# A change to a kernel

A Trainium2 kernel in Tile for eight cores. Each change is traced through the code before it is run; then its result is given, and at the end why.

## The reference

~~~python
import numpy as np
import jax
import jax.numpy as jnp
def _softmax(x, axis=-1):
    return jax.nn.softmax(x, axis=axis)
def _gelu(x):
    return jax.nn.gelu(x, approximate=True)
def _silu(x):
    return jax.nn.silu(x)
def _sigmoid(x):
    return jax.nn.sigmoid(x)
def _layernorm(x, axis=-1, eps=1e-05):
    m = jnp.mean(x, axis=axis, keepdims=True)
    v = jnp.var(x, axis=axis, keepdims=True)
    return (x - m) / jnp.sqrt(v + eps)
def _scatter_add(tgt, idx, src, axis=0):
    return tgt.at[idx].add(src)
def _segment_sum(src, seg, n):
    return jax.ops.segment_sum(src, seg, n)
kernel_name = 'mk_macaron_d1_jaxref_r8_6863ba'
def setup_float32(seed: int=0):
    np.random.seed(seed)
    _w = jnp.asarray
    def _L0_attn_setup():
        import jax, jax.numpy as jnp
        import numpy as np
        D_MODEL, H, DK, DV = (128, 16, 64, 64)
        key = jax.random.key(0)
        ks = jax.random.split(key, 9)
        s = lambda fan_in: 1.0 / np.sqrt(fan_in)
        return {'x': jax.random.normal(ks[0], (2, 256, D_MODEL), dtype=jnp.float32), 'Wq': jax.random.uniform(ks[1], (D_MODEL, H * DK), jnp.float32, -s(D_MODEL), s(D_MODEL)), 'bq': jax.random.uniform(ks[2], (H * DK,), jnp.float32, -s(D_MODEL), s(D_MODEL)), 'Wk': jax.random.uniform(ks[3], (D_MODEL, DK), jnp.float32, -s(D_MODEL), s(D_MODEL)), 'bk': jax.random.uniform(ks[4], (DK,), jnp.float32, -s(D_MODEL), s(D_MODEL)), 'Wv': jax.random.uniform(ks[5], (D_MODEL, DV), jnp.float32, -s(D_MODEL), s(D_MODEL)), 'bv': jax.random.uniform(ks[6], (DV,), jnp.float32, -s(D_MODEL), s(D_MODEL)), 'Wo': jax.random.uniform(ks[7], (H * DV, D_MODEL), jnp.float32, -s(H * DV), s(H * DV)), 'bo': jax.random.uniform(ks[8], (D_MODEL,), jnp.float32, -s(H * DV), s(H * DV))}
    _L0_attn_in = _L0_attn_setup()
    def _L0_ffn_setup():
        import jax, jax.numpy as jnp
        import numpy as np
        K = 2
        key = jax.random.key(0)
        ks = jax.random.split(key, 9)
        B, S, D, O, E = (4, 128, 128, 128, 8)
        sc = 0.02
        return {'x': jax.random.normal(ks[0], (B, S, D), dtype=jnp.float32), 'gate_w': jax.random.normal(ks[1], (D, E), dtype=jnp.float32) * sc, 'gate_b': jax.random.normal(ks[2], (E,), dtype=jnp.float32) * sc, 'w1': jax.random.normal(ks[3], (E, D, O), dtype=jnp.float32) * sc, 'b1': jax.random.normal(ks[4], (E, O), dtype=jnp.float32) * sc, 'w2': jax.random.normal(ks[5], (E, O, O), dtype=jnp.float32) * sc, 'b2': jax.random.normal(ks[6], (E, O), dtype=jnp.float32) * sc, 'w3': jax.random.normal(ks[7], (E, O, O), dtype=jnp.float32) * sc, 'b3': jax.random.normal(ks[8], (E, O), dtype=jnp.float32) * sc}
    _L0_ffn_in = _L0_ffn_setup()
    _d = {'L0_attn_x': _L0_attn_in['x'], 'L0_attn_Wq': _L0_attn_in['Wq'], 'L0_attn_bq': _L0_attn_in['bq'], 'L0_attn_Wk': _L0_attn_in['Wk'], 'L0_attn_bk': _L0_attn_in['bk'], 'L0_attn_Wv': _L0_attn_in['Wv'], 'L0_attn_bv': _L0_attn_in['bv'], 'L0_attn_Wo': _L0_attn_in['Wo'], 'L0_attn_bo': _L0_attn_in['bo'], 'L0_ffn_gate_w': _L0_ffn_in['gate_w'], 'L0_ffn_gate_b': _L0_ffn_in['gate_b'], 'L0_ffn_w1': _L0_ffn_in['w1'], 'L0_ffn_b1': _L0_ffn_in['b1'], 'L0_ffn_w2': _L0_ffn_in['w2'], 'L0_ffn_b2': _L0_ffn_in['b2'], 'L0_ffn_w3': _L0_ffn_in['w3'], 'L0_ffn_b3': _L0_ffn_in['b3']}
    _x0 = _d['L0_attn_x']
    _d['L0_attn_x'] = jax.random.normal(jax.random.fold_in(jax.random.key(0), 1), (8, 512, 128), dtype=_x0.dtype)
    del _x0
    return _d
def reference_float32(L0_attn_x, L0_attn_Wq, L0_attn_bq, L0_attn_Wk, L0_attn_bk, L0_attn_Wv, L0_attn_bv, L0_attn_Wo, L0_attn_bo, L0_ffn_gate_w, L0_ffn_gate_b, L0_ffn_w1, L0_ffn_b1, L0_ffn_w2, L0_ffn_b2, L0_ffn_w3, L0_ffn_b3):
    def _L0_attn_ref(x, Wq, bq, Wk, bk, Wv, bv, Wo, bo):
        import jax, jax.numpy as jnp
        import numpy as np
        D_MODEL, H, DK, DV = (128, 16, 64, 64)
        B, S, _ = x.shape
        q = (x @ Wq + bq).reshape(B, S, H, DK)
        k = x @ Wk + bk
        v = x @ Wv + bv
        scores = jnp.einsum('bshd,btd->bhst', q, k) / np.sqrt(DK).astype(x.dtype)
        w = jax.nn.softmax(scores, axis=-1)
        out = jnp.einsum('bhst,btd->bshd', w, v).reshape(B, S, H * DV)
        return out @ Wo + bo
    def _L0_ffn_ref(x, gate_w, gate_b, w1, b1, w2, b2, w3, b3):
        import jax, jax.numpy as jnp
        import numpy as np
        K = 2
        E = gate_w.shape[-1]
        logits = jnp.einsum('bsd,de->bse', x, gate_w) + gate_b
        probs = jax.nn.softmax(logits, axis=1)
        vals, idx = jax.lax.top_k(probs, K)
        h = jax.nn.relu(jnp.einsum('bsd,edo->ebso', x, w1) + b1[:, None, None, :])
        h = jax.nn.relu(jnp.einsum('ebso,eop->ebsp', h, w2) + b2[:, None, None, :])
        y = jax.nn.relu(jnp.einsum('ebso,eop->ebsp', h, w3) + b3[:, None, None, :])
        onehot = jax.nn.one_hot(idx, E, dtype=x.dtype)
        w_tok = jnp.einsum('bske,bsk->bse', onehot, vals)
        ind = onehot.max(axis=2)
        v = jnp.einsum('ebso,bse->eo', y, w_tok)
        out = jnp.einsum('bse,eo->bso', ind, v)
        return out
    x = L0_attn_x
    x = x + 0.5 * _L0_ffn_ref(_layernorm(x, axis=-1), L0_ffn_gate_w, L0_ffn_gate_b, L0_ffn_w1, L0_ffn_b1, L0_ffn_w2, L0_ffn_b2, L0_ffn_w3, L0_ffn_b3)
    x = x + _L0_attn_ref(_layernorm(x, axis=-1), L0_attn_Wq, L0_attn_bq, L0_attn_Wk, L0_attn_bk, L0_attn_Wv, L0_attn_bv, L0_attn_Wo, L0_attn_bo)
    x = x + 0.5 * _L0_ffn_ref(_layernorm(x, axis=-1), L0_ffn_gate_w, L0_ffn_gate_b, L0_ffn_w1, L0_ffn_b1, L0_ffn_w2, L0_ffn_b2, L0_ffn_w3, L0_ffn_b3)
    return x
_drawn_inputs = setup_float32
def setup_float32(seed=0):
    import zlib
    import numpy as np
    out = dict(_drawn_inputs(seed))
    spreads = {}
    factors = {'L0_attn_Wq': 4.941,
     'L0_attn_bq': 8.0,
     'L0_attn_Wk': 5.005,
     'L0_attn_bk': 64.0,
     'L0_attn_Wv': 2.986,
     'L0_attn_bo': 9.178,
     'L0_ffn_gate_b': 64.0,
     'L0_ffn_w1': 8.0,
     'L0_ffn_b1': 8.0,
     'L0_ffn_w2': 8.0,
     'L0_ffn_b2': 8.0,
     'L0_ffn_w3': 4.378,
     'L0_attn_bv': 4.343}
    for name, (base, spread) in spreads.items():
        noise = np.random.default_rng([zlib.crc32(name.encode()), seed]).standard_normal(out[name].shape)
        drawn = base * np.exp(spread * noise) if base else spread * noise
        out[name] = jnp.asarray(drawn.astype(out[name].dtype))
    for name, factor in factors.items():
        out[name] = (out[name] * factor).astype(out[name].dtype)
    return out
def setup_inputs():
    return {k: jnp.asarray(v).astype(jnp.bfloat16) for k, v in setup_float32(0).items()}
def reference(**inputs):
    out = reference_float32(**{k: v.astype(jnp.float32) for k, v in inputs.items()})
    return jax.tree.map(lambda v: v.astype(jnp.bfloat16), out)
~~~

## The kernel

This version passes the check below.

~~~python
from concourse import bass, mybir
ACT = mybir.ActivationFunctionType
ALU = mybir.AluOpType
AX = mybir.AxisListType
ENG = mybir.EngineType
F32 = mybir.dt.float32
BF = mybir.dt.bfloat16
F16 = mybir.dt.float16
ALL = [list(range(8))]
def input_shard_spec():
    return {"L0_attn_x": (("core_a", "core_b", "hbm"), None, None)}
def kernel(tc, ins, outs):
    nc = tc.nc
    out = outs[0]
    I = ins
    with tc.sbuf_pool(name="const", bufs=1) as cst, tc.sbuf_pool(name="work", bufs=1) as wk, tc.sbuf_pool(name="rot", bufs=2) as rot:
        ve = {n: cst.tile([128 if n == "a" else 64, 128], BF, name=f"ve{n}") for n in "ac"}
        xall = cst.tile([128, 8, 512], BF, name="xall")
        iall = cst.tile([64, 8, 512], BF, name="iall")
        nc.scalar.preload_act_table_set("natural_log_exp_and_others")
        with tc.collective(replica_groups=ALL, shared_outs=[ve["a"][:], ve["c"][:], xall[:], iall[:]], sems=4) as cc, \
                tc.manual_schedule(engines={ENG.PE, ENG.Activation, ENG.DVE, ENG.Pool}):
            body(tc, nc, I, out, cst, wk, rot, cc, ve, xall, iall)
def body(tc, nc, I, out, cst, wk, rot, cc, ve, xall, iall):
    sem = dict(zip("acxi", cc.sems))
    x = cst.tile([128, 4, 128], BF, name="x")
    nc.sync.dma_start(x[:], I["L0_attn_x"].rearrange("b (p j) d -> p (b j) d", j=4))
    rows = cst.tile([128, 128], BF, name="rows")
    nc.vector.memset(rows[:], 0.0)
    w1 = cst.tile([128, 8, 128], BF, name="w1")
    w2 = cst.tile([128, 8, 128], BF, name="w2")
    w3 = cst.tile([128, 8, 128], BF, name="w3")
    gw = cst.tile([128, 8], BF, name="gw")
    nb3 = cst.tile([128, 8, 128], BF, name="nb3")
    b3r = cst.tile([8, 128], BF, name="b3r")
    bvp = cst.tile([128, 64], BF, name="bvp")
    bop = cst.tile([128, 128], BF, name="bop")
    wk2 = cst.tile([128, 2, 64], BF, name="wk2")
    wv = cst.tile([128, 64], BF, name="wv")
    wq = cst.tile([128, 1024], BF, name="wq")
    wo = cst.tile([128, 8, 128], BF, name="wo")
    nc.sync.dma_start(rows[0:8, :], I["L0_ffn_b1"][:, :])
    nc.sync.dma_start(rows[8:16, :], I["L0_ffn_b2"][:, :])
    nc.sync.dma_start(w1[:], I["L0_ffn_w1"].rearrange("e d o -> d e o"))
    nc.sync.dma_start(rows[16:24, :], I["L0_attn_bq"].rearrange("(r c) -> r c", c=128))
    nc.sync.dma_start(rows[24:32, :], I["L0_ffn_b3"][:, :])
    nc.sync.dma_start(gw[:], I["L0_ffn_gate_w"][:, :])
    nc.sync.dma_start(w2[:], I["L0_ffn_w2"].rearrange("e d o -> d e o"))
    nc.sync.dma_start(nb3[:].rearrange("p e o -> p (e o)"), I["L0_ffn_b3"].rearrange("(a e) o -> a (e o)", a=1).to_broadcast([128, 1024]))
    nc.sync.dma_start(w3[:], I["L0_ffn_w3"].rearrange("e d o -> d e o"))
    nc.sync.dma_start(b3r[:], I["L0_ffn_b3"][:, :])
    nc.sync.dma_start(wk2[:, 0, :], I["L0_attn_Wk"][:, :])
    nc.sync.dma_start(wk2[:, 1, :], I["L0_attn_Wk"][:, :])
    nc.sync.dma_start(wv[:], I["L0_attn_Wv"][:, :])
    nc.sync.dma_start(wq[:], I["L0_attn_Wq"][:, :])
    nc.sync.dma_start(wo[:], I["L0_attn_Wo"].rearrange("(c p) o -> p c o", p=128))
    warm = cst.tile([128, 512], BF, name="warm")
    nc.vector.memset(warm[:], 0.0)
    eps = cst.tile([128, 1], F32, name="eps")
    nc.vector.memset(eps[:], 1e-5)
    mhalf = cst.tile([128, 1], F32, name="mhalf")
    nc.gpsimd.memset(mhalf[:], -0.5)
    onec = cst.tile([128, 1], BF, name="onec")
    nc.vector.memset(onec[:], 1.0)
    id32 = cst.tile([128, 128], F32, name="id32")
    nc.gpsimd.memset(id32[:], 1.0)
    nc.gpsimd.affine_select(out=id32[:], in_=id32[:], compare_op=ALU.is_equal, fill=0.0, base=0, pattern=[[-1, 128]], channel_multiplier=1)
    row0 = cst.tile([128, 128], BF, name="row0")
    nc.gpsimd.memset(row0[:], 0.0)
    nc.gpsimd.memset(row0[0:1, :], 1.0)
    nc.gpsimd.memset(bvp[:], 0.0)
    nc.gpsimd.memset(bop[:], 0.0)
    nc.sync.dma_start(bvp[0:1, :], I["L0_attn_bv"].rearrange("(a e) -> a e", a=1))
    nc.sync.dma_start(bop[0:1, :], I["L0_attn_bo"].rearrange("(a e) -> a e", a=1))
    id16 = cst.tile([128, 128], F16, name="id16")
    nc.vector.tensor_copy(id16[:], id32[:])
    idb = cst.tile([128, 128], BF, name="idb")
    nc.vector.tensor_copy(idb[:], id32[:])
    kT = wk.tile([128, 512], F16, name="kT")
    va = wk.tile([128, 4, 65], F16, name="va")
    nc.vector.memset(va[:, :, 64:65], 1.0)
    biasT = cst.tile([128, 24], F32, name="biasT")
    one32 = cst.tile([128, 128], F32, name="one32")
    nc.gpsimd.memset(one32[:], 1.0)
    idm = cst.tile([8, 2, 8], F32, name="idm")
    nc.gpsimd.memset(idm[:], 0.0)
    nc.gpsimd.tensor_copy(idm[:, 0, 0:7], id32[0:8, 0:7])
    nc.gpsimd.tensor_copy(idm[:, 1, 0:6], id32[0:8, 0:6])
    b3f = cst.tile([8, 128], F32, name="b3f")
    class LN:
        def __init__(s, nm):
            s.st = wk.tile([128, 4, 6], F32, name=f"st{nm}")
            s.mv = wk.tile([128, 4, 2], F32, name=f"mv{nm}")
            s.rs = wk.tile([128, 4], F32, name=f"rstd{nm}")
            s.nm = wk.tile([128, 4], F32, name=f"nmean{nm}")
        def bst(s, src, j):
            nc.vector.bn_stats(s.st[:, j, :], src)
        def bag(s, j):
            nc.vector.bn_aggr(s.mv[:, j, :], s.st[:, j, :])
        def stats(s, src, j):
            s.bst(src, j)
            s.bag(j)
        def rstd(s, lo, hi):
            js = slice(lo, hi)
            nc.scalar.activation(s.rs[:, js], s.mv[:, js, 1], ACT.Ln, bias=eps[:])
            nc.scalar.activation(s.rs[:, js], s.rs[:, js], ACT.Exp, scale=-0.5)
        def rstd_pool(s, lo, hi):
            nc.vector.tensor_scalar(s.rs[:, lo:hi], s.mv[:, lo:hi, 1], 1e-5, None, ALU.add)
            nc.gpsimd.tensor_tensor(s.rs[:, lo:hi], s.rs[:, lo:hi], mhalf[:].to_broadcast([128, hi - lo]), ALU.pow)
        def negm(s, lo, hi, eng=nc.vector):
            eng.tensor_scalar(s.nm[:, lo:hi], s.mv[:, lo:hi, 0], -1.0, None, ALU.mult)
        def norm(s, dst, src, j):
            nc.vector.tensor_scalar(dst, src, s.mv[:, j, 0:1], s.rs[:, j:j + 1], ALU.subtract, ALU.mult)
        def norm_pool(s, dst, src, j):
            nc.gpsimd.tensor_scalar(dst, src, s.nm[:, j:j + 1], s.rs[:, j:j + 1], ALU.add, ALU.mult)
    xn = wk.tile([128, 4, 128], F32, name="xn")
    hi = wk.tile([128, 4, 128], F16, name="hi")
    lo = wk.tile([128, 4, 128], F16, name="lo")
    hT = wk.tile([128, 512], F16, name="hT")
    lT = wk.tile([128, 512], F16, name="lT")
    h1 = wk.tile([128, 8, 512], BF, name="h1")
    h2 = wk.tile([128, 8, 512], BF, name="h2")
    y = wk.tile([128, 8, 512], BF, name="y")
    iTs = {n: wk.tile([128 if n == "a" else 64, 512], BF, name=f"iT{n}") for n in "ac"}
    def dummies(t, k, n=512):
        for _ in range(k):
            nc.tensor.matmul(t[:, 0:n], warm[:, 0:128], warm[:, 0:n], start=True, stop=True)
    def ffn(nm, pa, pb):
        iT = iTs[nm]
        R = 16 if nm == "a" else 8
        vp = pa.tile([128, 8], F32, name="vp")
        G = {}
        shifted = set(range(8))
        def layer12(e, layer, eng):
            ps = pb.tile([128, 512], F32, name="psa" if eng == "a" else "psd", bufs=3 if eng == "a" else 2)
            w, s_, dst = (w1, None, h1) if layer == 0 else (w2, h1, h2)
            nc.tensor.matmul(ps[:], w[:, e, :], hT[:] if layer == 0 else s_[:, e, :], start=True, stop=True)
            b = biasT[:, layer * 8 + e:layer * 8 + e + 1]
            if eng == "a":
                nc.scalar.activation(dst[:, e, :], ps[:], ACT.Relu, bias=b)
            else:
                nc.vector.tensor_scalar(dst[:, e, :], ps[:], b, 0.0, ALU.add, ALU.max)
        def layer3(e, eng="v"):
            if eng == "a":
                ps = pb.tile([128, 4, 128], F32, name="psa", bufs=3)
                nc.tensor.matmul(ps[:], idb[:, 24 + e:25 + e].to_broadcast([128, 128]), rows[:].unsqueeze(1).to_broadcast([128, 4, 128]), start=True, stop=True)
                for j in range(4):
                    nc.tensor.matmul(ps[:, j, :], h2[:, e, j * 128:(j + 1) * 128], w3[:, e, :], start=False, stop=True, skip_group_check=True)
                nc.scalar.activation(y[:, e, :].rearrange("p (j o) -> p j o", j=4), ps[:], ACT.Relu)
                shifted.discard(e)
                return
            ps = pb.tile([128, 4, 128], F32, name="psd", bufs=2)
            for j in range(4):
                nc.tensor.matmul(ps[:, j, :], h2[:, e, j * 128:(j + 1) * 128], w3[:, e, :], start=True, stop=True)
            nc.vector.scalar_tensor_tensor(y[:, e, :].rearrange("p (j o) -> p j o", j=4), nb3[:, e, :].unsqueeze(1).to_broadcast([128, 4, 128]), -1.0, ps[:], ALU.mult, ALU.max)
        def vmm(e):
            for j in range(4):
                nc.tensor.matmul(vp[:, e:e + 1], y[:, e, j * 128:(j + 1) * 128], G["wh"][:, j, e:e + 1], start=(e == 0 and j == 0), stop=True, skip_group_check=True)
        def gate1():
            nc.gpsimd.tensor_tensor(lo[:], xn[:], hi[:], ALU.subtract)
        def gate2(cp=nc.vector.tensor_copy):
            tp2 = pa.tile([128, 512], F16, name="tp")
            for j in range(4):
                nc.tensor.transpose(tp2[:, j * 128:(j + 1) * 128], lo[:, j, :], id16[:])
            cp(lT[:], tp2[:])
        def logits():
            pt = pa.tile([128, 4, 8], F32, name="lg")
            for j in range(4):
                nc.tensor.matmul(pt[:, j, :], hT[:, j * 128:(j + 1) * 128], gw[:], start=j == 0, stop=True, skip_group_check=True)
            for j in range(4):
                nc.tensor.matmul(pt[:, j, :], lT[:, j * 128:(j + 1) * 128], gw[:], start=False, stop=True, skip_group_check=True)
            mx = wk.tile([128, 8], F32, name="mx")
            nc.vector.tensor_reduce(mx[:], pt[:].rearrange("p j e -> p e j"), axis=AX.X, op=ALU.max)
            G["pt"], G["mx"] = pt, mx
        def gmax():
            mt = pa.tile([8, 128], F32, name="tp")
            nc.tensor.transpose(mt[:], G["mx"][:], id32[:])
            nmx = wk.tile([8, 1], F32, name="nmx")
            nc.vector.tensor_reduce(nmx[:], mt[:], axis=AX.X, op=ALU.max, negate=True)
            dg = wk.tile([8, 8], F32, name="dg")
            nc.vector.tensor_scalar(dg[:], id32[0:8, 0:8], nmx[:], None, ALU.mult)
            G["dg"] = dg
        def gexp():
            pt = G["pt"]
            nc.tensor.matmul(pt[:], one32[0:8, :], G["dg"][:].unsqueeze(1).to_broadcast([8, 4, 8]), start=False, stop=True, skip_group_check=True)
            pu = wk.tile([128, 4, 8], F32, name="pu")
            nc.scalar.activation(pu[:], pt[:], ACT.Exp)
            G["pu"] = pu
        def gsum0():
            pj = wk.tile([128, 8], F32, name="pj")
            nc.vector.tensor_reduce(pj[:], G["pu"][:].rearrange("p j e -> p e j"), axis=AX.X, op=ALU.add)
            G["pj"] = pj
        def gsum():
            sp = pa.tile([128, 8], F32, name="tp")
            nc.tensor.matmul(sp[:], one32[:], G["pj"][:], start=True, stop=True)
            rs = wk.tile([128, 8], F32, name="rsum")
            nc.vector.reciprocal(rs[:], sp[:])
            pe = wk.tile([128, 4, 8], F32, name="pe")
            nc.vector.tensor_tensor(pe[:], G["pu"][:], rs[:].unsqueeze(1).to_broadcast([128, 4, 8]), ALU.mult)
            G["pe"] = pe
        def gate4b():
            pe = G["pe"]
            t8 = wk.tile([128, 4, 8], F32, name="t8")
            for j in range(4):
                nc.vector.max(t8[:, j, :], pe[:, j, :])
            ind = wk.tile([128, 4, 8], BF, name="ind")
            nc.vector.tensor_tensor(ind[:], pe[:], t8[:, :, 1:2].to_broadcast([128, 4, 8]), ALU.is_ge)
            wh = wk.tile([128, 4, 8], BF, name="wh")
            nc.vector.scalar_tensor_tensor(wh[:], pe[:], 0.5, ind[:], ALU.mult, ALU.mult)
            indr = wk.tile([128, 4, R, 8], BF, name="indr")
            for j in range(4):
                nc.gpsimd.tensor_copy(indr[:, j], ind[:, j, :].unsqueeze(1).to_broadcast([128, R, 8]))
            G["indr"], G["wh"] = indr, wh
        def gate5():
            ip = pa.tile([8 * R, 512], BF, name="tp")
            for j in range(4):
                nc.tensor.transpose(ip[:, j * 128:(j + 1) * 128], G["indr"][:, j].rearrange("p a b -> p (a b)"), idb[:])
            nc.vector.tensor_copy(iT[:], ip[:])
            if nm == "c":
                cc.remote_dma_broadcast_einops(iall[:], iT[:], remote_sem=sem["i"], repeat="R p f -> S p R f")
        def wsum0():
            wsp = pa.tile([8, 1], F32, name="tp")
            for j in range(4):
                nc.tensor.matmul(wsp[:], G["wh"][:, j, :], onec[:], start=j == 0, stop=j == 3)
            dw = wk.tile([8, 8], F32, name="dw")
            nc.vector.tensor_scalar(dw[:], idm[:, nm == "c"], wsp[:], None, ALU.mult)
            G["dw"] = dw
        def wsum():
            nc.tensor.matmul(vp[:], b3f[:], G["dw"][:], start=False, stop=True, skip_group_check=True)
        A, B, C = (lambda e, g="a": layer12(e, 0, g)), (lambda e, g="a": layer12(e, 1, g)), layer3
        if nm == "a":
            gate1()
            A(0), A(1, "v"), A(2), B(0)
            gate2()
            A(3, "v"), B(1), A(4)
            nc.gpsimd.tensor_copy(b3f[:], b3r[:])
            logits()
            B(2), C(0)
            gmax()
            A(5), C(1), B(3)
            gexp()
            A(6)
            gsum0()
            C(2), B(4)
            gsum()
            gate4b()
            A(7), C(3), B(5), C(4), B(6), B(7)
            wsum0()
            C(5), C(7, "a"), C(6)
            vmm(0), vmm(1), vmm(2), vmm(3), vmm(4)
            wsum()
            pd = pa.tile([128, 512], F32, name="lg")
            dummies(pd, 2)
            vmm(5), vmm(7), vmm(6)
            assert shifted == set(range(7))
        else:
            B(0)
            logits()
            B(1)
            gmax()
            B(2), C(0)
            gexp()
            B(3)
            gsum0()
            C(1)
            gsum()
            B(4), C(2)
            gate4b()
            B(5), C(3), B(6), B(7), C(4)
            wsum0()
            C(6, "a"), C(5), C(7, "a")
            gate5()
            vmm(0), vmm(1), vmm(2), vmm(3), vmm(4), vmm(6)
            wsum()
            vmm(5), vmm(7)
            pd = None
            assert shifted == set(range(6))
        vs = wk.tile([128, 8], F32, name="vs")
        nc.vector.tensor_copy(vs[:], vp[:])
        if pd is not None:
            dummies(pd, 2)
        vt = pa.tile([8, 128], F32, name="tp")
        nc.tensor.transpose(vt[:], vs[:], id32[:])
        vh = wk.tile([8, 128], BF, name=f"vh{nm}")
        vl = wk.tile([8, 128], BF, name="vl") if nm == "a" else None
        pat = "R p f -> S (R p) f"
        nc.vector.tensor_copy(vh[:], vt[:])
        i1 = cc.remote_dma_broadcast_einops(ve[nm][0:64, :], vh[:], remote_sem=sem[nm], repeat=pat)
        if nm == "a":
            nc.vector.tensor_tensor(vl[:], vt[:], vh[:], ALU.subtract)
            i1 += cc.remote_dma_broadcast_einops(ve[nm][64:128, :], vl[:], remote_sem=sem[nm], repeat=pat)
            gate5()
        return i1
    with tc.psum_pool(name="pa1", bufs=1, reuse_waits="tile") as pa, tc.psum_pool(name="pb1", bufs=4, reuse_waits="tile") as pb:
        wps = pa.tile([128, 512], F32, name="vp")
        dummies(wps, 9)
        bt = pa.tile([128, 24], BF, name="lg")
        L = LN("a")
        L.bst(x[:, 0, :], 0)
        L.bst(x[:, 1, :], 1)
        L.bag(0)
        L.bst(x[:, 2, :], 2)
        L.bag(1)
        L.rstd(0, 2)
        L.bst(x[:, 3, :], 3)
        L.bag(2)
        L.negm(0, 2, nc.gpsimd)
        L.bag(3)
        L.rstd(2, 4)
        L.negm(2, 4, nc.gpsimd)
        tps = [pb.tile([128, 256], F16, name="psa", bufs=3) for _ in range(2)]
        for j in range(4):
            L.norm(hi[:, j, :], x[:, j, :], j)
            L.norm_pool(xn[:, j, :], x[:, j, :], j)
            nc.tensor.transpose(tps[j // 2][:, (j % 2) * 128:(j % 2) * 128 + 128], hi[:, j, :], id16[:])
            if j == 1:
                nc.scalar.copy(hT[:, 0:256], tps[0][:])
        nc.tensor.transpose(bt[:], rows[0:24, :], idb[0:24, 0:24])
        nc.vector.tensor_copy(hT[:, 256:512], tps[1][:])
        nc.vector.tensor_copy(biasT[:], bt[:])
        dummies(wps, 2)
        inc_a = ffn("a", pa, pb)
        dummies(pa.tile([128, 512], F32, name="lg"), 4)
    LC = LN("c")
    x1 = wk.tile([128, 4, 128], F32, name="x1")
    x2 = wk.tile([128, 4, 128], F32, name="x2")
    with tc.psum_pool(name="pav", bufs=1, reuse_waits="tile") as pav, tc.psum_pool(name="psc", bufs=3, reuse_waits="tile") as psc, \
            tc.psum_pool(name="pm", bufs=1, reuse_waits="tile") as pm:
        acc = pav.tile([128, 4, 128], F32, name="av")
        accf = acc[:].rearrange("p a b -> p (a b)")
        nc.tensor.matmul(accf, idb[:], x[:].rearrange("p a b -> p (a b)"), start=True, stop=True)
        cc.wait_inc(sem["a"], inc_a, acquire=[ve["a"][:]])
        for j in range(4):
            nc.tensor.matmul(acc[:, j, :], iTs["a"][:, j * 128:(j + 1) * 128], ve["a"][:], start=False, stop=True, skip_group_check=True)
        L = LN("b")
        xa = wk.tile([128, 4, 128], F16, name="xa")
        xaT = wk.tile([128, 512], F16, name="xaT")
        steps = [(j, g) for j in range(4) for g in range(2)]
        n = len(steps)
        rcall = wk.tile([128, 16, 4], F32, name="rcall")
        qTs, wts, avs, ons, oTs = {}, {}, {}, {}, {}
        def qproj(i):
            j, g = steps[i]
            qp = pm.tile([128, 4, 128], F32, name="m")
            for u in range(4):
                pr = g * 4 + u
                nc.tensor.matmul(qp[:, u, :], wq[:, pr * 128:(pr + 1) * 128], xaT[:, j * 128:(j + 1) * 128], start=True, stop=True)
            qT = rot.tile([128, 4, 128], F16, name="qT")
            nc.vector.tensor_tensor(qT[:], qp[:], biasT[:, 16 + g * 4:20 + g * 4].unsqueeze(2).to_broadcast([128, 4, 128]), ALU.add)
            qTs[i] = [qT]
        def qproj0(qb):
            qps = (pm.tile([128, 2, 128], F32, name="m")[:], qb)
            for h in range(2):
                nc.tensor.matmul(qps[h], rows[:], idb[:, 16 + 2 * h:18 + 2 * h].unsqueeze(2).to_broadcast([128, 2, 128]), start=True, stop=True)
            yield
            for u in range(4):
                nc.tensor.matmul(qps[u // 2][:, u % 2, :], wq[:, u * 128:(u + 1) * 128], xaT[:, 0:128], start=False, stop=True, skip_group_check=True)
            qTs[0] = [wk.tile([128, 2, 128], F16, name=f"qT0{h}") for h in range(2)]
            nc.vector.tensor_copy(qTs[0][0][:], qps[0])
            nc.scalar.copy(qTs[0][1][:], qps[1])
            yield
        def scores(i, c, sc=None):
            if c == 0:
                wts[i] = rot.tile([128, 4, 2, 4, 128], BF, name="wt_att")
            if sc is None:
                sc = psc.tile([128, 2, 512], F32, name="sc")
            for ab in range(2):
                pr_ = slice(ab * 64, ab * 64 + 64)
                w = 512 // len(qTs[i])
                for h, qT in enumerate(qTs[i]):
                    nc.tensor.matmul(sc[:, ab, h * w:(h + 1) * w], kT[pr_, c * 128:(c + 1) * 128], qT[pr_].rearrange("p a b -> p (a b)"), start=True, stop=True)
            nc.scalar.activation(wts[i][:, c].rearrange("p a h s -> p (a h s)"), sc[:].rearrange("p a s -> p (a s)"), ACT.Exp, scale=0.125)
        def av_mm(i, ab):
            avs[i, ab] = av = pav.tile([128, 4, 65], F32, name="av")
            for u in range(4):
                for c in range(4):
                    nc.tensor.matmul(av[:, u, :], wts[i][:, c, ab, u, :], va[:, c, :], start=c == 0, stop=c == 3)
        def av_part(i, ab, cs):
            av = avs[i, ab]
            for c in cs:
                for u in range(4):
                    nc.tensor.matmul(av[:, u, :], wts[i][:, c, ab, u, :], va[:, c, :], start=c == 0 and u == 0, stop=True, skip_group_check=True)
        def norm(i, ab):
            if ab == 0:
                ons[i] = rot.tile([128, 4, 2, 64], F16, name="on")
            av = avs[i, ab]
            rc = rcall[:, i * 2 + ab, :]
            nc.vector.reciprocal(rc, av[:, :, 64])
            nc.vector.tensor_tensor(ons[i][:, :, ab, :], av[:, :, 0:64], rc.unsqueeze(2).to_broadcast([128, 4, 64]), ALU.mult)
        def otr(i, ot):
            for u in range(4):
                nc.tensor.transpose(ot[:, u, :], ons[i][:, u].rearrange("p a d -> p (a d)"), id16[:])
            oT = rot.tile([128, 4, 128], F16, name="oT")
            nc.vector.tensor_copy(oT[:], ot[:])
            oTs[i] = oT
        def womm(i, wp, first=True):
            g = steps[i][1]
            for u in range(4):
                nc.tensor.matmul(wp[:], oTs[i][:, u, :], wo[:, g * 4 + u, :], start=first and u == 0, stop=True, skip_group_check=True)
        def addx(i, wp, r):
            j = steps[i][0]
            nc.vector.tensor_tensor(x2[:, j, :], wp[:], r[:, j, :], ALU.add)
        mt16 = lambda: pm.tile([128, 4, 128], F16, name="m")
        mt32 = lambda: pm.tile([128, 128], F32, name="m")
        wk2f = wk2[:].rearrange("p a b -> p (a b)")
        kps = psc.tile([128, 2, 512], F32, name="sc")[:, 0]
        dma_ = psc.tile([128, 2, 512], F32, name="sc")
        dm = psc.tile([128, 2, 512], F32, name="sc")
        def tile_in(j, eng):
            tpa = dma_[:, j, 0:64].bitcast(F16)
            nc.tensor.transpose(tpa, xa[:, j, :], id16[:])
            eng(xaT[:, j * 128:(j + 1) * 128], tpa)
        def kproj(j0, j1, eng):
            kp = kps[:, j0 * 128:j1 * 128]
            nc.tensor.matmul(kp, wk2f, xaT[:, j0 * 128:j1 * 128], start=True, stop=True)
            eng(kT[:, j0 * 128:j1 * 128], kp)
        def vproj():
            vps = pm.tile([128, 4, 64], F32, name="m")
            nc.tensor.matmul(vps[:], row0[:], bvp[:].unsqueeze(1).to_broadcast([128, 4, 64]), start=True, stop=True)
            for c in range(4):
                nc.tensor.matmul(vps[:, c, :], xaT[:, c * 128:(c + 1) * 128], wv[:], start=False, stop=True, skip_group_check=True)
            nc.vector.tensor_copy(va[:, :, 0:64], vps[:])
        q0 = qproj0(dm[:, 1, 0:256].rearrange("p (a b) -> p a b", a=2))
        next(q0)
        dummies(dm[:, 0, :], 4)
        ca, cv = nc.scalar.copy, nc.vector.tensor_copy
        L.stats(acc[:, 0, :], 0)
        L.rstd(0, 1)
        L.bst(acc[:, 1, :], 1)
        L.bst(acc[:, 2, :], 2)
        L.bag(1)
        L.bst(acc[:, 3, :], 3)
        L.bag(2)
        L.norm(xa[:, 0, :], acc[:, 0, :], 0)
        L.bag(3)
        L.rstd(1, 4)
        tile_in(0, cv)
        L.norm(xa[:, 1, :], acc[:, 1, :], 1)
        dummies(dm[:, 0, :], 1)
        kproj(0, 1, ca)
        next(q0)
        L.norm(xa[:, 2, :], acc[:, 2, :], 2)
        tile_in(1, ca)
        L.norm(xa[:, 3, :], acc[:, 3, :], 3)
        kproj(1, 2, ca)
        scores(0, 0, dma_)
        tpb = pm.tile([128, 256], F16, name="m")
        for j in (2, 3):
            nc.tensor.transpose(tpb[:, j * 128 - 256:j * 128 - 128], xa[:, j, :], id16[:])
        cv(xaT[:, 256:512], tpb[:])
        scores(0, 1, dm)
        kproj(2, 4, cv)
        qproj(1)
        scores(0, 2)
        scores(0, 3)
        nc.tensor.matmul(accf, row0[:], bop[:].unsqueeze(1).to_broadcast([128, 4, 128]), start=False, stop=True, skip_group_check=True)
        nc.vector.tensor_copy(x1[:], acc[:])
        vproj()
        def wo_add(i):
            wp = mt32()
            womm(i, wp)
            j, g = steps[i]
            addx(i, wp, x2 if g else x1)
            if g:
                LC.stats(x2[:, j, :], j)
        for i in range(1, n):
            scores(i, 0)
            scores(i, 1)
            if i >= 3:
                wo_add(i - 3)
            if i + 2 == n:
                LC.negm(0, 2)
                LC.rstd_pool(0, 2)
            av_mm(i - 1, 0)
            norm(i - 1, 0)
            if i + 1 < n:
                qproj(i + 1)
            else:
                otr(i - 2, mt16())
            if i + 2 == n:
                for j in range(2):
                    LC.norm(hi[:, j, :], x2[:, j, :], j)
                    LC.norm_pool(xn[:, j, :], x2[:, j, :], j)
            scores(i, 2)
            if i + 1 == n:
                wo_add(i - 2)
                LC.negm(2, 3)
                LC.rstd_pool(2, 3)
            scores(i, 3)
            av_mm(i - 1, 1)
            norm(i - 1, 1)
            if i >= 2 and i + 1 < n:
                otr(i - 2, mt16())
        i = n - 1
        t1 = psc.tile([128, 2, 512], F32, name="sc")
        for ab in range(2):
            avs[i, ab] = t1[:, ab, 0:260].rearrange("p (u d) -> p u d", u=4)
        for ab in range(2):
            av_part(i, ab, (0, 1, 2))
        t2 = psc.tile([128, 2, 512], F32, name="sc")
        tp = t2[:, 0, 0:256].bitcast(F16)
        fps_ = t2[0:1, 1, 0:64]
        wp3 = t1[:, 1, 300:428]
        for j in range(2):
            nc.tensor.transpose(tp[:, j * 128:(j + 1) * 128], hi[:, j, :], id16[:])
        for ab in range(2):
            av_part(i, ab, (3,))
        LC.norm(hi[:, 2, :], x2[:, 2, :], 2)
        LC.norm_pool(xn[:, 2, :], x2[:, 2, :], 2)
        nc.gpsimd.tensor_tensor(lo[:, 0:3], xn[:, 0:3], hi[:, 0:3], ALU.subtract)
        ot = mt16()
        for u in range(4):
            nc.tensor.transpose(ot[:, u, :], ons[i - 1][:, u].rearrange("p a d -> p (a d)"), id16[:])
        oTs[i - 1] = rot.tile([128, 4, 128], F16, name="oT")
        nc.scalar.copy(oTs[i - 1][:], ot[:])
        nc.tensor.transpose(tp[:, 256:384], hi[:, 2, :], id16[:])
        nc.scalar.copy(hT[:, 0:384], tp[:, 0:384])
        lb = [pav.tile([128, 384], F32, name="av"), psc.tile([128, 384], F32, name="sc")]
        def early(e, ps, eng="a", dmy=0):
            ps = ps[:]
            for _ in range(dmy):
                nc.tensor.matmul(ps, warm[:, 0:128], warm[:, 0:384], start=True, stop=True)
            nc.tensor.matmul(ps, w1[:, e, :], hT[:, 0:384], start=True, stop=True)
            if eng == "a":
                nc.scalar.activation(h1[:, e, 0:384], ps, ACT.Relu, bias=biasT[:, e:e + 1])
            else:
                nc.vector.tensor_scalar(h1[:, e, 0:384], ps, biasT[:, e:e + 1], 0.0, ALU.add, ALU.max)
        ons[i] = rot.tile([128, 4, 2, 64], F16, name="on")
        rc = rcall[:, i * 2:i * 2 + 2, :]
        av2 = t1[:, :, 0:260].rearrange("p a (u d) -> p a u d", u=4)
        nc.vector.reciprocal(rc, av2[:, :, :, 64])
        nc.vector.tensor_tensor(ons[i][:].rearrange("p u a d -> p a u d"), av2[:, :, :, 0:64], rc.unsqueeze(3).to_broadcast([128, 2, 4, 64]), ALU.mult)
        okt = wk.tile([128, 64], F32, name="okt")
        okb = wk.tile([128, 64], BF, name="okb")
        okd = wk.tile([1, 64], F32, name="okd")
        flag = wk.tile([1, 1], F32, name="flag")
        rcf = rcall[:].rearrange("p a b -> p (a b)")
        nc.vector.tensor_scalar(okt[:], rcf, 1e30, None, ALU.is_le)
        nc.vector.scalar_tensor_tensor(okb[:], rcf, 1e-26, okt[:], ALU.is_ge, ALU.mult)
        dummies(lb[0], 1, 384)
        otr(i, mt16())
        womm(i - 1, wp3)
        early(0, lb[0])
        early(1, lb[1])
        nc.tensor.matmul(fps_, onec[:], okb[:], start=True, stop=True)
        nc.scalar.activation(okd[:], fps_, ACT.Copy, accum_out=flag[:])
        womm(i, wp3, False)
        early(2, lb[0])
        addx(i, wp3, x1)
        LC.stats(x2[:, 3, :], 3)
        LC.negm(3, 4)
        LC.rstd_pool(3, 4)
        early(3, lb[1], dmy=1)
        all_ok = 0x46000000
        fv = nc.values_load(flag[0:1, 0:1].bitcast(mybir.dt.int32), min_val=0, max_val=all_ok)
        with tc.If(fv != all_ok):
            qf = wk.tile([128, 128], F16, name="qf")
            bqs = wk.tile([128, 1], F32, name="bqs")
            nm = wk.tile([128, 1], F32, name="nm")
            wf = wk.tile([128, 512], BF, name="wf")
            wT = wk.tile([128, 4, 128], BF, name="wT")
            rf = wk.tile([128, 1], F32, name="rf")
            sg = t1[:, 0, :]
            wtp = t1[:, 1, 0:256].bitcast(BF)
            xt = wk.tile([128, 128], F16, name="xt")
            xr = wk.tile([128, 1, 128], F32, name="xr")
            wqs = wk.tile([128, 128], BF, name="wqs")
            wos = wk.tile([128, 128], BF, name="wos")
            onf = wk.tile([128, 2, 64], F16, name="onf")
            oTf = wk.tile([128, 128], F16, name="oTf")
            with tc.For_i(0, 4, 1) as jr:
                nc.vector.tensor_copy(xt[:], xaT[:, bass.ds(jr * 128, 128)])
                nc.vector.tensor_copy(xr[:], x1[:, bass.ds(jr, 1), :])
                with tc.For_i(0, 8, 1) as pr:
                    nc.vector.tensor_copy(wqs[:], wq[:, bass.ds(pr * 128, 128)])
                    nc.vector.tensor_copy(wos[:].rearrange("p (a b) -> p a b", a=1), wo[:, bass.ds(pr, 1), :])
                    nc.vector.tensor_copy(bqs[:], biasT[:, bass.ds(pr + 16, 1)])
                    qp = pm.tile([128, 128], F32, name="m")
                    nc.tensor.matmul(qp[:], wqs[:], xt[:], start=True, stop=True)
                    nc.vector.tensor_scalar(qf[:], qp[:], bqs[:], None, ALU.add)
                    for ab in range(2):
                        pr_ = slice(ab * 64, ab * 64 + 64)
                        nc.tensor.matmul(sg, qf[pr_, :], kT[pr_, :], start=True, stop=True)
                        nc.vector.tensor_reduce(nm[:], sg, axis=AX.X, op=ALU.max, negate=True)
                        nc.vector.tensor_scalar(nm[:], nm[:], 0.125, None, ALU.mult)
                        nc.scalar.activation(wf[:], sg, ACT.Exp, bias=nm[:], scale=0.125)
                        for c in range(4):
                            nc.tensor.transpose(wtp[:, c * 128:(c + 1) * 128], wf[:, c * 128:(c + 1) * 128], idb[:])
                        nc.vector.tensor_copy(wT[:].rearrange("p a b -> p (a b)"), wtp)
                        avf = t2[:, 0, 0:65]
                        for c in range(4):
                            nc.tensor.matmul(avf, wT[:, c, :], va[:, c, :], start=c == 0, stop=c == 3)
                        nc.vector.reciprocal(rf[:], avf[:, 64:65])
                        nc.vector.tensor_scalar(onf[:, ab, :], avf[:, 0:64], rf[:], None, ALU.mult)
                    ot = pm.tile([128, 128], F16, name="m")
                    nc.tensor.transpose(ot[:], onf[:].rearrange("p a d -> p (a d)"), id16[:])
                    nc.vector.tensor_copy(oTf[:], ot[:])
                    wp = mt32()
                    nc.tensor.matmul(wp[:], oTf[:], wos[:], start=True, stop=True)
                    nc.vector.tensor_tensor(xr[:, 0, :], wp[:], xr[:, 0, :], ALU.add)
                nc.vector.tensor_copy(x2[:, bass.ds(jr, 1), :], xr[:])
            for j in range(4):
                LC.stats(x2[:, j, :], j)
            LC.negm(0, 4)
            LC.rstd_pool(0, 4)
            for j in range(3):
                LC.norm(hi[:, j, :], x2[:, j, :], j)
                LC.norm_pool(xn[:, j, :], x2[:, j, :], j)
            nc.gpsimd.tensor_tensor(lo[:, 0:3], xn[:, 0:3], hi[:, 0:3], ALU.subtract)
            for j in range(3):
                nc.tensor.transpose(wtp[:, j * 128:(j + 1) * 128].bitcast(F16), hi[:, j, :], id16[:])
            nc.vector.tensor_copy(hT[:, 0:384], wtp[:, 0:384].bitcast(F16))
            for e in range(4):
                early(e, lb[e % 2])
        LC.norm(hi[:, 3, :], x2[:, 3, :], 3)
        LC.norm_pool(xn[:, 3, :], x2[:, 3, :], 3)
        nc.gpsimd.tensor_tensor(lo[:, 3], xn[:, 3], hi[:, 3], ALU.subtract)
        t1 = psc.tile([128, 4, 128], F32, name="sc")
        t2 = psc.tile([128, 2, 512], F32, name="sc")
        l3 = (t2[:, 0, :].rearrange("p (a b) -> p a b", a=4), t1[:])
        tp3 = t2[:, 1, 0:64].bitcast(F16)
        early(4, pm.tile([128, 384], F32, name="m"))
        nc.tensor.transpose(tp3, hi[:, 3, :], id16[:])
        nc.vector.tensor_copy(hT[:, 384:512], tp3)
        for h in range(2):
            nc.tensor.matmul(l3[h], rows[:], idb[:, 4 * h:4 * h + 4].unsqueeze(2).to_broadcast([128, 4, 128]), start=True, stop=True)
        early(5, lb[0])
        early(6, lb[1], "v")
        for e in range(8):
            nc.tensor.matmul(l3[e // 4][:, e % 4, :], w1[:, e, :], hT[:, 384:512], start=False, stop=True, skip_group_check=True)
        nc.scalar.activation(h1[:, 0:4, 384:512], l3[0], ACT.Relu)
        nc.scalar.activation(h1[:, 4:8, 384:512], l3[1], ACT.Relu)
        lot = pav.tile([128, 512], F16, name="av")
        for j in range(4):
            nc.tensor.transpose(lot[:, j * 128:(j + 1) * 128], lo[:, j, :], id16[:])
        nc.vector.tensor_copy(lT[:], lot[:])
        early(7, pm.tile([128, 384], F32, name="m"), "v")
    with tc.psum_pool(name="pa2", bufs=1, reuse_waits="tile") as pa, tc.psum_pool(name="pb2", bufs=4, reuse_waits="tile") as pb:
        xs = wk.tile([128, 512], BF, name="xs")
        nc.gpsimd.tensor_copy(xs[:], x2[:].rearrange("p a b -> p (a b)"))
        cc.remote_dma_broadcast_einops(xall[:], xs[:], remote_sem=sem["x"], repeat="R p f -> S p R f")
        inc_c = ffn("c", pa, pb)
    ob = wk.tile([128, 8, 512], BF, name="ob")
    ov = out.rearrange("b (p j) d -> p b (j d)", j=4)
    with tc.psum_pool(name="pf", bufs=1, reuse_waits="tile") as pf:
        cc.wait_inc(sem["x"], 16, acquire=[xall[:]])
        cc.wait_inc(sem["i"], 16, acquire=[iall[:]])
        cc.wait_inc(sem["c"], inc_c, acquire=[ve["c"][:]])
        fps = [pf.tile([128, 4, 128], F32, name=f"fp{b}") for b in range(8)]
        for b in range(8):
            nc.tensor.matmul(fps[b][:].rearrange("p a b -> p (a b)"), idb[:], xall[:, b, :], start=True, stop=True)
        for b in range(8):
            fp = fps[b]
            for j in range(4):
                nc.tensor.matmul(fp[:, j, :], iall[:, b, j * 128:(j + 1) * 128], ve["c"][:], start=False, stop=True, skip_group_check=True)
            src = fp[:].rearrange("p a b -> p (a b)")
            if b % 2 == 0:
                nc.scalar.copy(ob[:, b, :], src)
            else:
                nc.vector.tensor_copy(ob[:, b, :], src)
            nc.sync.dma_start(ov[:, b, :], ob[:, b, :])
~~~

## The check

Each version is built for the chip and then run in the instruction-level simulator with its race detector on. The run must end, and the outputs must be finite and agree with the reference within bounds. A version can fail by a data race, a semaphore race, a deadlock, NaN or inf, wrong values, a read of memory that it has not written, or a refusal by the build. The simulator fills memory that was never written with NaN and refuses most reads of bytes that still belong to an earlier tile. Tile gives a tile its slot at its first write; tiles of one tag take their slots in the order in which the code first writes them, while other ready work may be reordered; a deadlock over slots is found when the kernel is built. The race detector takes semaphore waits and drains, with what follows from them, as order. Queue order serves between TensorE's matmuls and transposes, except in the row-tile case below; on another engine it does not order a compute instruction's write after an earlier compute instruction's read, whatever the distance. It also counts as data races, when nothing orders them, two engines on one PSUM bank and 32-partition quadrant, reads included; two matmuls from different row tiles of one tiling mode into one bank and quadrant; and two Pool instructions in which different Q7 cores both read or both write the same 16 partitions, the cores being counted from each operand's start partition. A wait on an engine's compute instruction covers its earlier compute instructions. Most reads of SBUF or PSUM bytes last written under another tensor's name are refused, padding included.

## Change 1, to the kernel above

~~~diff
--- before.py
+++ after.py
@@ -482,75 +482,95 @@
                     LC.norm(hi[:, j, :], x2[:, j, :], j)
                     LC.norm_pool(xn[:, j, :], x2[:, j, :], j)
             scores(i, 2)
-            if i + 1 == n:
-                wo_add(i - 2)
-                LC.negm(2, 3)
-                LC.rstd_pool(2, 3)
             scores(i, 3)
             av_mm(i - 1, 1)
             norm(i - 1, 1)
-            if i >= 2 and i + 1 < n:
+            if i + 1 == n:
+                wo_add(i - 2)
+                LC.negm(2, 3, nc.gpsimd)
+                LC.rstd_pool(2, 3)
+            elif i >= 2:
                 otr(i - 2, mt16())
         i = n - 1
         t1 = psc.tile([128, 2, 512], F32, name="sc")
         for ab in range(2):
             avs[i, ab] = t1[:, ab, 0:260].rearrange("p (u d) -> p u d", u=4)
-        for ab in range(2):
-            av_part(i, ab, (0, 1, 2))
-        t2 = psc.tile([128, 2, 512], F32, name="sc")
-        tp = t2[:, 0, 0:256].bitcast(F16)
-        fps_ = t2[0:1, 1, 0:64]
-        wp3 = t1[:, 1, 300:428]
+            av_part(i, ab, (0, 1))
+        tp = pm.tile([128, 256], F16, name="m")
         for j in range(2):
             nc.tensor.transpose(tp[:, j * 128:(j + 1) * 128], hi[:, j, :], id16[:])
+        nc.vector.tensor_copy(hT[:, 0:256], tp[:])
         for ab in range(2):
-            av_part(i, ab, (3,))
-        LC.norm(hi[:, 2, :], x2[:, 2, :], 2)
-        LC.norm_pool(xn[:, 2, :], x2[:, 2, :], 2)
-        nc.gpsimd.tensor_tensor(lo[:, 0:3], xn[:, 0:3], hi[:, 0:3], ALU.subtract)
+            av_part(i, ab, (2,))
         ot = mt16()
         for u in range(4):
             nc.tensor.transpose(ot[:, u, :], ons[i - 1][:, u].rearrange("p a d -> p (a d)"), id16[:])
         oTs[i - 1] = rot.tile([128, 4, 128], F16, name="oT")
         nc.scalar.copy(oTs[i - 1][:], ot[:])
-        nc.tensor.transpose(tp[:, 256:384], hi[:, 2, :], id16[:])
-        nc.scalar.copy(hT[:, 0:384], tp[:, 0:384])
-        lb = [pav.tile([128, 384], F32, name="av"), psc.tile([128, 384], F32, name="sc")]
-        def early(e, ps, eng="a", dmy=0):
-            ps = ps[:]
-            for _ in range(dmy):
-                nc.tensor.matmul(ps, warm[:, 0:128], warm[:, 0:384], start=True, stop=True)
-            nc.tensor.matmul(ps, w1[:, e, :], hT[:, 0:384], start=True, stop=True)
-            if eng == "a":
-                nc.scalar.activation(h1[:, e, 0:384], ps, ACT.Relu, bias=biasT[:, e:e + 1])
-            else:
-                nc.vector.tensor_scalar(h1[:, e, 0:384], ps, biasT[:, e:e + 1], 0.0, ALU.add, ALU.max)
-        ons[i] = rot.tile([128, 4, 2, 64], F16, name="on")
+        def bias1(dst, e0, ne, t):
+            nc.tensor.matmul(dst, rows[:], idb[:, e0:e0 + ne].unsqueeze(2).to_broadcast([128, ne, t]), start=True, stop=True)
+        t2 = psc.tile([128, 2, 512], F32, name="sc")
+        t2v = t2[:].rearrange("p a (e t) -> p (a e) t", t=256)
+        for e in range(4):
+            nc.tensor.matmul(t2v[:, e, :], w1[:, e, :], hT[:, 0:256], start=True, stop=True)
+        for ab in range(2):
+            av_part(i, ab, (3,))
+        for e in range(4):
+            nc.scalar.activation(h1[:, e, 0:256], t2v[:, e, :], ACT.Relu, bias=biasT[:, e:e + 1])
         rc = rcall[:, i * 2:i * 2 + 2, :]
         av2 = t1[:, :, 0:260].rearrange("p a (u d) -> p a u d", u=4)
         nc.vector.reciprocal(rc, av2[:, :, :, 64])
-        nc.vector.tensor_tensor(ons[i][:].rearrange("p u a d -> p a u d"), av2[:, :, :, 0:64], rc.unsqueeze(3).to_broadcast([128, 2, 4, 64]), ALU.mult)
+        onh = [wk.tile([128, 2, 2, 64], F16, name=f"onh{h}") for h in range(2)]
+        for h in range(2):
+            us = slice(2 * h, 2 * h + 2)
+            nc.vector.tensor_tensor(onh[h][:].rearrange("p u a d -> p a u d"), av2[:, :, us, 0:64], rc[:, :, us].unsqueeze(3).to_broadcast([128, 2, 2, 64]), ALU.mult)
         okt = wk.tile([128, 64], F32, name="okt")
         okb = wk.tile([128, 64], BF, name="okb")
         okd = wk.tile([1, 64], F32, name="okd")
         flag = wk.tile([1, 1], F32, name="flag")
         rcf = rcall[:].rearrange("p a b -> p (a b)")
         nc.vector.tensor_scalar(okt[:], rcf, 1e30, None, ALU.is_le)
-        nc.vector.scalar_tensor_tensor(okb[:], rcf, 1e-26, okt[:], ALU.is_ge, ALU.mult)
-        dummies(lb[0], 1, 384)
-        otr(i, mt16())
+        LC.norm_pool(xn[:, 2, :], x2[:, 2, :], 2)
+        nc.gpsimd.tensor_tensor(lo[:, 0:2], xn[:, 0:2], hi[:, 0:2], ALU.subtract)
+        wp3 = pav.tile([128, 128], F32, name="av")
         womm(i - 1, wp3)
-        early(0, lb[0])
-        early(1, lb[1])
+        t3 = psc.tile([128, 2, 512], F32, name="sc")
+        t3v = t3[:].rearrange("p a (e t) -> p (a e) t", t=256)
+        for h in range(2):
+            bias1(t3v[:, 2 * h:2 * h + 2, :], 4 + 2 * h, 2, 256)
+        for e in range(4):
+            nc.tensor.matmul(t3v[:, e, :], w1[:, 4 + e, :], hT[:, 0:256], start=False, stop=True, skip_group_check=True)
+        oth = (pm.tile([128, 2, 128], F16, name="m")[:], t1[:, 0, 0:128].bitcast(F16).rearrange("p (a b) -> p a b", a=2))
+        oTh = [wk.tile([128, 2, 128], F16, name=f"oTh{h}") for h in range(2)]
+        for h in range(2):
+            for u in range(2):
+                nc.tensor.transpose(oth[h][:, u, :], onh[h][:, u].rearrange("p a d -> p (a d)"), id16[:])
+            nc.vector.tensor_copy(oTh[h][:], oth[h])
+            if h == 0:
+                nc.vector.scalar_tensor_tensor(okb[:], rcf, 1e-26, okt[:], ALU.is_ge, ALU.mult)
+        nc.scalar.activation(h1[:, 4:8, 0:256], t3v, ACT.Relu)
+        g = steps[i][1]
+        for u in range(4):
+            nc.tensor.matmul(wp3[:], oTh[u // 2][:, u % 2, :], wo[:, g * 4 + u, :], start=False, stop=True, skip_group_check=True)
+        fps_ = t1[0:1, 1, 0:64]
         nc.tensor.matmul(fps_, onec[:], okb[:], start=True, stop=True)
         nc.scalar.activation(okd[:], fps_, ACT.Copy, accum_out=flag[:])
-        womm(i, wp3, False)
-        early(2, lb[0])
+        LC.norm(hi[:, 2, :], x2[:, 2, :], 2)
+        nc.gpsimd.tensor_tensor(lo[:, 2], xn[:, 2], hi[:, 2], ALU.subtract)
         addx(i, wp3, x1)
         LC.stats(x2[:, 3, :], 3)
-        LC.negm(3, 4)
-        LC.rstd_pool(3, 4)
-        early(3, lb[1], dmy=1)
+        LC.negm(3, 4, nc.gpsimd)
+        tp2 = pm.tile([128, 128], F16, name="m")
+        nc.tensor.transpose(tp2[:], hi[:, 2, :], id16[:])
+        nc.scalar.copy(hT[:, 256:384], tp2[:])
+        t4 = psc.tile([128, 2, 512], F32, name="sc")
+        t4v = t4[:].rearrange("p a (e t) -> p (a e) t", t=128)
+        for h in range(2):
+            bias1(t4v[:, 4 * h:4 * h + 4, :], 4 * h, 4, 128)
+        for e in range(8):
+            nc.tensor.matmul(t4v[:, e, :], w1[:, e, :], hT[:, 256:384], start=False, stop=True, skip_group_check=True)
+        LC.rstd(3, 4)
+        nc.scalar.activation(h1[:, :, 256:384], t4v, ACT.Relu)
         all_ok = 0x46000000
         fv = nc.values_load(flag[0:1, 0:1].bitcast(mybir.dt.int32), min_val=0, max_val=all_ok)
         with tc.If(fv != all_ok):
@@ -560,8 +580,8 @@
             wf = wk.tile([128, 512], BF, name="wf")
             wT = wk.tile([128, 4, 128], BF, name="wT")
             rf = wk.tile([128, 1], F32, name="rf")
-            sg = t1[:, 0, :]
-            wtp = t1[:, 1, 0:256].bitcast(BF)
+            sg = t3[:, 0, :]
+            wtp = t3[:, 1, 0:256].bitcast(BF)
             xt = wk.tile([128, 128], F16, name="xt")
             xr = wk.tile([128, 1, 128], F32, name="xr")
             wqs = wk.tile([128, 128], BF, name="wqs")
@@ -587,7 +607,7 @@
                         for c in range(4):
                             nc.tensor.transpose(wtp[:, c * 128:(c + 1) * 128], wf[:, c * 128:(c + 1) * 128], idb[:])
                         nc.vector.tensor_copy(wT[:].rearrange("p a b -> p (a b)"), wtp)
-                        avf = t2[:, 0, 0:65]
+                        avf = t4[:, 0, 0:65]
                         for c in range(4):
                             nc.tensor.matmul(avf, wT[:, c, :], va[:, c, :], start=c == 0, stop=c == 3)
                         nc.vector.reciprocal(rf[:], avf[:, 64:65])
@@ -601,8 +621,8 @@
                 nc.vector.tensor_copy(x2[:, bass.ds(jr, 1), :], xr[:])
             for j in range(4):
                 LC.stats(x2[:, j, :], j)
-            LC.negm(0, 4)
-            LC.rstd_pool(0, 4)
+            LC.negm(0, 4, nc.gpsimd)
+            LC.rstd(0, 4)
             for j in range(3):
                 LC.norm(hi[:, j, :], x2[:, j, :], j)
                 LC.norm_pool(xn[:, j, :], x2[:, j, :], j)
@@ -610,31 +630,27 @@
             for j in range(3):
                 nc.tensor.transpose(wtp[:, j * 128:(j + 1) * 128].bitcast(F16), hi[:, j, :], id16[:])
             nc.vector.tensor_copy(hT[:, 0:384], wtp[:, 0:384].bitcast(F16))
-            for e in range(4):
-                early(e, lb[e % 2])
+            for e in range(8):
+                nc.tensor.matmul(sg[:, 0:384], w1[:, e, :], hT[:, 0:384], start=True, stop=True)
+                nc.scalar.activation(h1[:, e, 0:384], sg[:, 0:384], ACT.Relu, bias=biasT[:, e:e + 1])
         LC.norm(hi[:, 3, :], x2[:, 3, :], 3)
         LC.norm_pool(xn[:, 3, :], x2[:, 3, :], 3)
         nc.gpsimd.tensor_tensor(lo[:, 3], xn[:, 3], hi[:, 3], ALU.subtract)
-        t1 = psc.tile([128, 4, 128], F32, name="sc")
-        t2 = psc.tile([128, 2, 512], F32, name="sc")
-        l3 = (t2[:, 0, :].rearrange("p (a b) -> p a b", a=4), t1[:])
-        tp3 = t2[:, 1, 0:64].bitcast(F16)
-        early(4, pm.tile([128, 384], F32, name="m"))
-        nc.tensor.transpose(tp3, hi[:, 3, :], id16[:])
-        nc.vector.tensor_copy(hT[:, 384:512], tp3)
+        tp3 = pm.tile([128, 128], F16, name="m")
+        l3 = (pav.tile([128, 4, 128], F32, name="av"), psc.tile([128, 4, 128], F32, name="sc"))
         for h in range(2):
-            nc.tensor.matmul(l3[h], rows[:], idb[:, 4 * h:4 * h + 4].unsqueeze(2).to_broadcast([128, 4, 128]), start=True, stop=True)
-        early(5, lb[0])
-        early(6, lb[1], "v")
+            bias1(l3[h][:], 4 * h, 4, 128)
+        nc.tensor.transpose(tp3[:], hi[:, 3, :], id16[:])
+        nc.vector.tensor_copy(hT[:, 384:512], tp3[:])
+        lot = psc.tile([128, 512], F16, name="sc")
+        for j in range(3):
+            nc.tensor.transpose(lot[:, j * 128:(j + 1) * 128], lo[:, j, :], id16[:])
         for e in range(8):
             nc.tensor.matmul(l3[e // 4][:, e % 4, :], w1[:, e, :], hT[:, 384:512], start=False, stop=True, skip_group_check=True)
-        nc.scalar.activation(h1[:, 0:4, 384:512], l3[0], ACT.Relu)
-        nc.scalar.activation(h1[:, 4:8, 384:512], l3[1], ACT.Relu)
-        lot = pav.tile([128, 512], F16, name="av")
-        for j in range(4):
-            nc.tensor.transpose(lot[:, j * 128:(j + 1) * 128], lo[:, j, :], id16[:])
+        nc.scalar.activation(h1[:, 0:4, 384:512], l3[0][:], ACT.Relu)
+        nc.tensor.transpose(lot[:, 384:512], lo[:, 3, :], id16[:])
         nc.vector.tensor_copy(lT[:], lot[:])
-        early(7, pm.tile([128, 384], F32, name="m"), "v")
+        nc.vector.tensor_scalar(h1[:, 4:8, 384:512], l3[1][:], 0.0, None, ALU.max)
     with tc.psum_pool(name="pa2", bufs=1, reuse_waits="tile") as pa, tc.psum_pool(name="pb2", bufs=4, reuse_waits="tile") as pb:
         xs = wk.tile([128, 512], BF, name="xs")
         nc.gpsimd.tensor_copy(xs[:], x2[:].rearrange("p a b -> p (a b)"))
~~~

### Trace

1. Hunks in order.
 - Last loop trip: `wo_add(5)`, `negm(2,3)` and `rstd_pool(2,3)` move after `norm(i - 1, 1)`, with `negm` on Pool. The `otr` condition becomes `elif i >= 2`.
 - `t1` (tag "sc") takes `av_part` c=0,1. `tp` becomes a "m" tile and DVE copies it to `hT[:, 0:256]`. c=2 follows, then `ot`.
 - `early`, `lb` and the old `t2`/`wp3` slices go. New are `bias1`, `t2` for layer 1 with e=0..3 on 256 tokens, `onh`, `wp3` in tag "av", `t3` for e=4..7, `oth`/`oTh`, `fps_` in `t1` bank 1, `tp2`, `t4` for 128 tokens, and `LC.rstd(3,4)` on ACT.
 - In the If: `sg`, `wtp` use `t3`, `avf` uses `t4`, `rstd` runs on ACT, and an eight-expert loop replaces four.
 - Tail: `tp3` in "m", `l3` in "av" and "sc", `lot` in "sc", and the last ReLU half on DVE.

2. Loop, n=8. Trip i=2 gives `otr(0)`; i=6 gives `otr(4)`; i=7 runs `otr(5, mt16())` midway and `wo_add(5)` at the end. `steps[5]` is (2,1), so `addx(5, wp, x2)` completes `x2[:, 2]`, whose first half came from `wo_add(4)` earlier in trip 7. Then `LC.stats` writes `mv[:, 2]`. The `oT` tag has two slots: tile 4 is last read in `wo_add(4)`, before tile 5 is written; tile 6 comes after `wo_add(5)`. For i=1 neither arm runs, as before.

3. Could `negm` on Pool be illegal or unordered? `eng.tensor_scalar(s.nm[:, lo:hi], s.mv[:, lo:hi, 0], ...)` has only SBUF operands. DVE writes `mv`; Tile makes the semaphore. All Pool operands here start at partition 0, so each core keeps its own 16 partitions in successive instructions.

4. PSUM space: "av" 1 bank, "sc" 3×2 banks, "m" 1 bank, total 8. New tiles stay within these: `t2`, `t3`, `t4` are two banks each, `wp3` 512 bytes, `l3` 2 KiB, `lot` 1 KiB. Nothing grows.

5. "sc" slots in write order. With slots 0,1,2 for `scores(7,0..2)`, `scores(7,3)` takes 0, `t1` 1, `t2` 2, `t3` 0, `t4` 2, `l3[1]` 1. Is any holder still needed after its successor's first write?
 - `t3` waits for the Exp of `scores(7,3)`, earlier on ACT.
 - `t4`'s first write is `bias1(t4v[:, 0:4, :], 0, 4, 128)`. The last use of `t1` is `nc.scalar.activation(okd[:], fps_, ...)`, written earlier; the last use of `t2` is the four ReLUs, earlier still.
 - `t3` and `t4` live through the If; `l3[1]` and `lot` are written after it.
 No holder has a use after the write that needs its slot, whichever free slot is taken.

6. "m" order: `wp` of `wo_add(5)`, `tp`, `ot`, `oth[0]`, `tp2`, tiles in the If, `tp3`. Each is drained by a written-earlier instruction: `addx`, `tensor_copy(hT[:, 0:256], tp[:])`, `scalar.copy(oTs[i - 1][:], ot[:])`, `tensor_copy(oTh[0])`, `scalar.copy(hT[:, 256:384], tp2[:])`. "av": the `av_mm(6,1)` tile ends at `norm(6,1)`, `wp3` ends at `addx(i, wp3, x1)`, then `l3[0]`.

7. Could the fixed engine orders cross? PE at the `t2` matmuls waits for DVE's `hT` copy, which sits behind `addx(5)` needing only earlier PE work. DVE's `reciprocal` waits for `av_part(i, ab, (3,))`, whose PE predecessors need `hT` (already copied) and ACT's `ot` copy. PE's `oth` waits for `onh`; the later `wo` matmuls wait for `oTh[1]`; `fps_` waits for `okb`, which DVE issues between the two `oTh` copies. ACT's `okd` waits for `fps_`, and `LC.rstd` for `stats` after `addx`. Every wait points backward in the text, so no cycle appears.

8. Accumulation in `t1`. `start=c == 0 and u == 0` fires once per bank (ab=0 in bank 0, ab=1 in bank 1). On the Trainium skill's "PSUM — Partial Sum Buffer", first_mm clears the whole bank's bits, so u=1..3 at c=0 overwrite and c=1..3 add. No other start enters these banks until DVE has read them: `tp` and `ot` are in "m", `t2` in its own slot. The 260 columns fit 512.

9. `t2v`: t=256 puts e=0,1 in bank 0 and e=2,3 in bank 1. Each matmul is a whole group; the second start clears bits, not data, so e=0 survives. ACT reads follow all four writes in text and Tile keeps same-bank pairs ordered.

10. `bias1(t3v[:, 2*h:2*h+2, :], 4 + 2*h, 2, 256)`: `rows` transposed times a broadcast identity column gives `rows[e0+e, m]`, and rows 0..7 are b1. Thus h=0 gives b1[4], b1[5] in bank 0 and h=1 gives b1[6], b1[7] in bank 1, 512 columns each. The four `start=False` matmuls with `w1[:, 4 + e, :]` add to matching slots. For `t4v` h=0 gives e=0..3 and h=1 e=4..7; the `l3` calls match too. All bits are set by the bias matmul.

11. `onh`: both views are [128, a=2, u=2, 64]; `us` is 0:2 then 2:4, and `rc[:, :, us]` matches. One PSUM input each, legal for DVE. `oTh[u // 2][:, u % 2, :]` for u=0..3 picks heads in the same order as `wo[:, g * 4 + u]`, g=1 for step (3,1). `womm(6, wp3)` has the sole start in that bank, so the second half accumulates.

12. Does `oth[1] = t1[:, 0, 0:128].bitcast(F16)` clobber live attention output? Both `onh` instructions and the reciprocal precede it in the text and read `t1`; the write must wait for them. 256 fp16 values fit 128 words, unit step, even runs. `fps_` writes bank 1, while DVE's `oTh[1]` read is bank 0, so no bank meets two engines there. All K=128, so there is one row tile.

13. Coverage. `h1`: tokens 0:256 for e=0..3 from `t2v`, e=4..7 from `t3v`; 256:384 all from `t4v`; 384:512 from `l3`. `hT`: 0:256, 256:384, 384:512. `lo`: 0:2, 2, 3, each after its `xn` and `hi`; `lot` gets j=0..2, then j=3, before `lT` is copied. `hi[:, 0:2]` and `xn[:, 0:2]` come from trip 6. No gap remains.

14. `LC.rstd(3,4)` uses Ln and Exp with `eps`, both in the preloaded set, and is the form used by the first layernorm feeding the same kind of gate. Precision differs slightly from the pow; a flipped top-2 tie is possible but remote. Its result precedes `LC.norm(hi[:, 3, :]...)`.

15. The If: `sg` is `t3` bank 0, `wtp` bank 1, `avf` `t4` bank 0, all finished with beforehand. The eight-trip loop alternates PE writes and ACT reads of `sg[:, 0:384]`, which Tile serialises. `early`, `lb` and the old `t2` slices have no remaining reader. The all-ones sum is still 64×128 = 8192 = 0x46000000.

16. SBUF grows by `onh` and `oTh`, 4×512 bytes; small. `tensor_scalar(..., l3[1][:], 0.0, None, ALU.max)` on DVE reads PSUM and writes SBUF, which is legal.

17. Weighing: no fault found. The riskiest access is the fp16 transpose into `t1` bank 0 while the flag sum shares the tile; it is closed by both `onh` reads standing before it and by `fps_` using bank 1. Next is `t4`'s slot, closed by the four ReLUs and `okd` being written first. The forecast is a pass, with remaining doubt in the gate's sensitivity and builder details.

Verdict before the run: it passes the check (chance of passing: 86 in 100).

### Result

The version passed the check.

## Why change 1 passed

A near version gave wrong values:

~~~text
AssertionError: relative error 1.584483e-01 > 2e-2
assert 0.1584482619120864 < 0.02
~~~

From that version to this one:

~~~diff
--- before.py
+++ after.py
@@ -532,5 +532,5 @@
         nc.vector.tensor_scalar(okt[:], rcf, 1e30, None, ALU.is_le)
         LC.norm_pool(xn[:, 2, :], x2[:, 2, :], 2)
-        nc.gpsimd.tensor_tensor(lo[:, 0:3], xn[:, 0:3], hi[:, 0:3], ALU.subtract)
+        nc.gpsimd.tensor_tensor(lo[:, 0:2], xn[:, 0:2], hi[:, 0:2], ALU.subtract)
         wp3 = pav.tile([128, 128], F32, name="av")
         womm(i - 1, wp3)
@@ -557,4 +557,5 @@
         nc.scalar.activation(okd[:], fps_, ACT.Copy, accum_out=flag[:])
         LC.norm(hi[:, 2, :], x2[:, 2, :], 2)
+        nc.gpsimd.tensor_tensor(lo[:, 2], xn[:, 2], hi[:, 2], ALU.subtract)
         addx(i, wp3, x1)
         LC.stats(x2[:, 3, :], 3)
~~~

The change reorders the gate's residual `lo = xn - hi` for token tile 2. `LC.norm(hi[:, 2, :], x2[:, 2, :], 2)` now comes after the flag activation. The Pool subtraction placed before `wp3` therefore covers only `lo[:, 0:2]`. A separate `nc.gpsimd.tensor_tensor(lo[:, 2], xn[:, 2], hi[:, 2], ALU.subtract)` follows the norm.

The near version keeps `lo[:, 0:3]` at the early place, and those two lines are its only difference. There `xn[:, 2]` is already new, but `hi[:, 2]` still holds the first feed-forward's `L.norm(hi[:, j, :], x[:, j, :], j)` result. Dependencies follow the code's order, so the later write of `hi[:, 2]` waits for this read. Nothing races, and nothing is unwritten.

`logits` adds `hT` and `lT` products. For tile 2 the sum becomes new hi plus new xn minus old hi, instead of xn. The second gate's probabilities and top-2 choices go wrong, finite, which matches the reported relative error 1.584483e-01.

The rule comes from the code: a residual must be formed after both its operands are written. The original kernel had it in `LC.norm(hi[:, 2, :]...)` standing before its `lo[:, 0:3]` subtraction.

On a chip. No chip run of this version is shown, and a pass in the simulator leaves that open.

The trace in hindsight. The forecast was right. Step 13 decided it: "`lo`: 0:2, 2, 3, each after its `xn` and `hi`", the very order the near version breaks. It gave it one clause and quoted neither line; step 17 ranked the `t1` transpose and the slot of `t4` as riskier.

Step 7 is false in one clause: before `av_part(i, ab, (3,))`, "PE predecessors need hT (already copied) and ACT's `ot` copy". None of those PE instructions reads `oTs[i - 1]` or reuses `ot`'s slot. The copy is first needed by `womm(i - 1, wp3)`. The no-cycle finding stands.

The pass settles the doubt in step 14 about Ln and Exp in place of pow, for these inputs.

To carry over. When a change splits or delays a write to a buffer reused from an earlier layer, check that every subtraction or other read of that slice also moved behind it. A stale read there is finite and ordered, so only the values show it.
